# Clean-up of the quantised FFN's semaphore list and of the top-level program that runs the four phases

A Trainium2 kernel in raw Bass, reviewed for correctness before it was run.

## The reference

~~~python
import numpy as np
import jax
import jax.numpy as jnp
def _softmax(x, axis=-1):
    return jax.nn.softmax(x, axis=axis)
def _gelu(x):
    return jax.nn.gelu(x, approximate=True)
def _silu(x):
    return jax.nn.silu(x)
def _sigmoid(x):
    return jax.nn.sigmoid(x)
def _layernorm(x, axis=-1, eps=1e-05):
    m = jnp.mean(x, axis=axis, keepdims=True)
    v = jnp.var(x, axis=axis, keepdims=True)
    return (x - m) / jnp.sqrt(v + eps)
def _scatter_add(tgt, idx, src, axis=0):
    return tgt.at[idx].add(src)
def _segment_sum(src, seg, n):
    return jax.ops.segment_sum(src, seg, n)
kernel_name = 'mk_xattn_ffn_d2_seqx_r4_b618c0'
def setup_inputs(seed: int=0):
    np.random.seed(seed)
    _w = jnp.asarray
    def _rec_inputs():
        import jax
        import jax.numpy as jnp
        _rk = jax.random.key(seed)
        x = -0.0005146 + 1 * jax.random.normal(jax.random.fold_in(_rk, 1), (4, 1024, 256), jnp.float32)
        _lenS = 1024 - jax.random.randint(jax.random.fold_in(_rk, 7), (4,), 0, max(1, 1024 // 4) + 1, jnp.int32)
        _lenS2 = 77 - jax.random.randint(jax.random.fold_in(_rk, 8), (4,), 0, max(1, 77 // 4) + 1, jnp.int32)
        _ctx_768P = jax.random.normal(jax.random.fold_in(_rk, 11), (4, 16, 192), jnp.float32)
        _ctx_768c = jax.random.dirichlet(jax.random.fold_in(_rk, 511), 0.3 * jnp.ones((16,), jnp.float32), (4, 77))
        _ctx_768t = jnp.einsum('bsk,bkd->bsd', _ctx_768c, _ctx_768P)
        _ctx_768t = _ctx_768t * jax.lax.rsqrt(jnp.mean(jnp.square(_ctx_768t)) + 1e-12) * 0.953939
        ctx_768 = -0.00040386 + 0.999972 * (_ctx_768t + 0.3 * jax.random.normal(jax.random.fold_in(_rk, 611), (4, 77, 192), jnp.float32))
        _validS = jnp.arange(1024)[None, :] < _lenS[:, None]
        _validS2 = jnp.arange(77)[None, :] < _lenS2[:, None]
        _causal = jnp.tril(jnp.ones((1024, 1024), dtype=bool))
        mask_BxS2_bk0 = jnp.logical_not(jnp.broadcast_to(_validS2[:, :], (4, 77)))
        return (x, ctx_768, mask_BxS2_bk0)
    x, ctx_768, mask_BxS2_bk0 = _rec_inputs()
    def _L0_xattn_setup():
        import jax, jax.numpy as jnp
        import numpy as np
        DIM_IN, DIM_LAT, DIM_HEAD = (192, 256, 64)
        INNER = max(DIM_LAT, DIM_IN)
        HEADS = INNER // DIM_HEAD
        SCALE = DIM_HEAD ** (-0.5)
        RMS_EPS = 1e-08
        LN_EPS = 1e-05
        def layernorm(x, g, b):
            mu = jnp.mean(x, axis=-1, keepdims=True)
            var = jnp.mean((x - mu) ** 2, axis=-1, keepdims=True)
            return (x - mu) * jax.lax.rsqrt(var + LN_EPS) * g + b
        def rmsnorm(x, gamma):
            norm = jnp.sqrt(jnp.sum(x * x, axis=-1, keepdims=True)) * x.shape[-1] ** (-0.5)
            return x / jnp.maximum(norm, RMS_EPS) * gamma
        key = jax.random.key(seed)
        ks = jax.random.split(key, 12)
        b, n, m = (4, 1024, 128)
        x = jax.random.normal(ks[0], (b, n, DIM_IN), jnp.float32)
        latents = jax.random.normal(ks[1], (b, m, DIM_LAT), jnp.float32)
        mask = jax.random.randint(ks[2], (b, n), 0, 2).astype(bool)
        s = lambda k, sh, fan: jax.random.normal(k, sh, jnp.float32) * fan ** (-0.5)
        return {'x': x, 'latents': latents, 'mask': mask, 'ln_x_g': jnp.ones((DIM_IN,), jnp.float32), 'ln_x_b': jnp.zeros((DIM_IN,), jnp.float32), 'ln_l_g': jnp.ones((DIM_LAT,), jnp.float32), 'ln_l_b': jnp.zeros((DIM_LAT,), jnp.float32), 'qn_g': jnp.ones((DIM_HEAD,), jnp.float32), 'kn_g': jnp.ones((DIM_HEAD,), jnp.float32), 'Wq': s(ks[3], (INNER, DIM_LAT), DIM_LAT), 'Wkv': s(ks[4], (2 * INNER, DIM_IN), DIM_IN), 'Wlkv': s(ks[5], (2 * INNER, DIM_LAT), DIM_LAT), 'Wo': s(ks[6], (DIM_LAT, INNER), INNER), 'bo': jnp.zeros((DIM_LAT,), jnp.float32)}
    _L0_xattn_all = _L0_xattn_setup()
    _L0_xattn_in = {k: v for k, v in _L0_xattn_all.items() if k in ('ln_x_g', 'ln_x_b', 'ln_l_g', 'ln_l_b', 'qn_g', 'kn_g', 'Wq', 'Wkv', 'Wlkv', 'Wo', 'bo')}
    del _L0_xattn_all
    def _L0_ffn_setup():
        import jax, jax.numpy as jnp
        import numpy as np
        QMAX = 127.0
        def _ste_round(v):
            return v + jax.lax.stop_gradient(jnp.round(v) - v)
        def _act_fake_quant(x, clip_factor):
            scale = jax.nn.sigmoid(clip_factor) * jnp.max(jnp.abs(x)) / QMAX
            return jnp.clip(_ste_round(x / scale), -QMAX - 1.0, QMAX) * scale
        def _weight_fake_quant(w):
            scale = jnp.max(jnp.abs(w), axis=1, keepdims=True) / QMAX
            return jnp.clip(_ste_round(w / scale), -QMAX - 1.0, QMAX) * scale
        key = jax.random.key(seed)
        k1, k2, k3, k4 = jax.random.split(key, 4)
        B, S, H, I = (8, 2048, 256, 704)
        return {'x': jax.random.normal(k1, (B, S, H), dtype=jnp.float32), 'clip_x': jnp.full((1,), 4.0, dtype=jnp.float32), 'clip_down': jnp.full((1,), 4.0, dtype=jnp.float32), 'w_gate': jax.random.normal(k2, (I, H), dtype=jnp.float32) * 0.02, 'w_up': jax.random.normal(k3, (I, H), dtype=jnp.float32) * 0.02, 'w_down': jax.random.normal(k4, (H, I), dtype=jnp.float32) * 0.02}
    _L0_ffn_all = _L0_ffn_setup()
    _L0_ffn_in = {k: v for k, v in _L0_ffn_all.items() if k in ('clip_x', 'clip_down', 'w_gate', 'w_up', 'w_down')}
    del _L0_ffn_all
    def _L1_xattn_setup():
        import jax, jax.numpy as jnp
        import numpy as np
        NUM_HEADS = 16
        CLAMP = 10000.0
        key = jax.random.key(seed)
        ks = jax.random.split(key, 8)
        B, Nq, Nkv, Cq, Ckv = (4, 512, 512, 256, 192)
        s_q = 1.0 / np.sqrt(Cq)
        s_kv = 1.0 / np.sqrt(Ckv)
        return {'query': jax.random.normal(ks[0], (B, Nq, Cq), jnp.float32), 'key_value': jax.random.normal(ks[1], (B, Nkv, Ckv), jnp.float32), 'Wq': jax.random.normal(ks[2], (Cq, Cq), jnp.float32) * s_q, 'bq': jnp.zeros((Cq,), jnp.float32), 'Wk': jax.random.normal(ks[3], (Ckv, Cq), jnp.float32) * s_kv, 'bk': jnp.zeros((Cq,), jnp.float32), 'Wv': jax.random.normal(ks[4], (Ckv, Cq), jnp.float32) * s_kv, 'bv': jnp.zeros((Cq,), jnp.float32), 'Wo': jax.random.normal(ks[5], (Cq, Cq), jnp.float32) * s_q, 'bo': jnp.zeros((Cq,), jnp.float32)}
    _L1_xattn_all = _L1_xattn_setup()
    _L1_xattn_in = {k: v for k, v in _L1_xattn_all.items() if k in ('Wq', 'bq', 'Wk', 'bk', 'Wv', 'bv', 'Wo', 'bo')}
    del _L1_xattn_all
    def _L1_ffn_setup():
        import jax, jax.numpy as jnp
        import numpy as np
        MAX_THRESHOLD = 0.125
        key = jax.random.key(seed)
        ks = jax.random.split(key, 5)
        B, S, D, FF, E = (2, 512, 256, 1024, 8)
        sd = 1.0 / np.sqrt(D)
        sf = 1.0 / np.sqrt(FF)
        return {'inputs': jax.random.normal(ks[0], (B, S, D), dtype=jnp.float32), 'Wg': jax.random.normal(ks[1], (D, E), dtype=jnp.float32) * sd, 'bg': jnp.zeros((E,), dtype=jnp.float32), 'Wt': jax.random.normal(ks[2], (D, 1), dtype=jnp.float32) * sd, 'bt': jnp.zeros((1,), dtype=jnp.float32), 'W1': jax.random.normal(ks[3], (E, D, FF), dtype=jnp.float32) * sd, 'b1': jnp.zeros((E, FF), dtype=jnp.float32), 'W2': jax.random.normal(ks[4], (E, FF, D), dtype=jnp.float32) * sf, 'b2': jnp.zeros((E, D), dtype=jnp.float32)}
    _L1_ffn_all = _L1_ffn_setup()
    _L1_ffn_in = {k: v for k, v in _L1_ffn_all.items() if k in ('Wg', 'bg', 'Wt', 'bt', 'W1', 'b1', 'W2', 'b2')}
    del _L1_ffn_all
    return {'x': x, 'ctx_768': ctx_768, 'mask_BxS2_bk0': mask_BxS2_bk0, 'L0_xattn_ln_x_g': _L0_xattn_in['ln_x_g'], 'L0_xattn_ln_x_b': _L0_xattn_in['ln_x_b'], 'L0_xattn_ln_l_g': _L0_xattn_in['ln_l_g'], 'L0_xattn_ln_l_b': _L0_xattn_in['ln_l_b'], 'L0_xattn_qn_g': _L0_xattn_in['qn_g'], 'L0_xattn_kn_g': _L0_xattn_in['kn_g'], 'L0_xattn_Wq': _L0_xattn_in['Wq'], 'L0_xattn_Wkv': _L0_xattn_in['Wkv'], 'L0_xattn_Wlkv': _L0_xattn_in['Wlkv'], 'L0_xattn_Wo': _L0_xattn_in['Wo'], 'L0_xattn_bo': _L0_xattn_in['bo'], 'L0_ffn_clip_x': _L0_ffn_in['clip_x'], 'L0_ffn_clip_down': _L0_ffn_in['clip_down'], 'L0_ffn_w_gate': _L0_ffn_in['w_gate'], 'L0_ffn_w_up': _L0_ffn_in['w_up'], 'L0_ffn_w_down': _L0_ffn_in['w_down'], 'L1_xattn_Wq': _L1_xattn_in['Wq'], 'L1_xattn_bq': _L1_xattn_in['bq'], 'L1_xattn_Wk': _L1_xattn_in['Wk'], 'L1_xattn_bk': _L1_xattn_in['bk'], 'L1_xattn_Wv': _L1_xattn_in['Wv'], 'L1_xattn_bv': _L1_xattn_in['bv'], 'L1_xattn_Wo': _L1_xattn_in['Wo'], 'L1_xattn_bo': _L1_xattn_in['bo'], 'L1_ffn_Wg': _L1_ffn_in['Wg'], 'L1_ffn_bg': _L1_ffn_in['bg'], 'L1_ffn_Wt': _L1_ffn_in['Wt'], 'L1_ffn_bt': _L1_ffn_in['bt'], 'L1_ffn_W1': _L1_ffn_in['W1'], 'L1_ffn_b1': _L1_ffn_in['b1'], 'L1_ffn_W2': _L1_ffn_in['W2'], 'L1_ffn_b2': _L1_ffn_in['b2']}
def reference(x, ctx_768, mask_BxS2_bk0, L0_xattn_ln_x_g, L0_xattn_ln_x_b, L0_xattn_ln_l_g, L0_xattn_ln_l_b, L0_xattn_qn_g, L0_xattn_kn_g, L0_xattn_Wq, L0_xattn_Wkv, L0_xattn_Wlkv, L0_xattn_Wo, L0_xattn_bo, L0_ffn_clip_x, L0_ffn_clip_down, L0_ffn_w_gate, L0_ffn_w_up, L0_ffn_w_down, L1_xattn_Wq, L1_xattn_bq, L1_xattn_Wk, L1_xattn_bk, L1_xattn_Wv, L1_xattn_bv, L1_xattn_Wo, L1_xattn_bo, L1_ffn_Wg, L1_ffn_bg, L1_ffn_Wt, L1_ffn_bt, L1_ffn_W1, L1_ffn_b1, L1_ffn_W2, L1_ffn_b2):
    import jax
    import jax.numpy as jnp
    def _L0_xattn_ref(x, latents, mask, ln_x_g, ln_x_b, ln_l_g, ln_l_b, qn_g, kn_g, Wq, Wkv, Wlkv, Wo, bo):
        import jax, jax.numpy as jnp
        import numpy as np
        DIM_IN, DIM_LAT, DIM_HEAD = (192, 256, 64)
        INNER = max(DIM_LAT, DIM_IN)
        HEADS = INNER // DIM_HEAD
        SCALE = DIM_HEAD ** (-0.5)
        RMS_EPS = 1e-08
        LN_EPS = 1e-05
        def layernorm(x, g, b):
            mu = jnp.mean(x, axis=-1, keepdims=True)
            var = jnp.mean((x - mu) ** 2, axis=-1, keepdims=True)
            return (x - mu) * jax.lax.rsqrt(var + LN_EPS) * g + b
        def rmsnorm(x, gamma):
            norm = jnp.sqrt(jnp.sum(x * x, axis=-1, keepdims=True)) * x.shape[-1] ** (-0.5)
            return x / jnp.maximum(norm, RMS_EPS) * gamma
        b, n, _ = x.shape
        m = latents.shape[1]
        xn = layernorm(x, ln_x_g, ln_x_b)
        ln = layernorm(latents, ln_l_g, ln_l_b)
        q = ln @ Wq.T
        kv = jnp.concatenate([xn @ Wkv.T, ln @ Wlkv.T], axis=1)
        k, v = (kv[..., :INNER], kv[..., INNER:])
        split_heads = lambda t: t.reshape(t.shape[0], t.shape[1], HEADS, DIM_HEAD).transpose(0, 2, 1, 3)
        q, k, v = (split_heads(q), split_heads(k), split_heads(v))
        qn = rmsnorm(q, qn_g) * SCALE
        kn = rmsnorm(k, kn_g)
        attn = jnp.einsum('bhid,bhjd->bhij', qn, kn)
        full_mask = jnp.pad(mask, ((0, 0), (0, m)), constant_values=True)
        attn = jnp.where(full_mask[:, None, None, :], attn, -jnp.finfo(attn.dtype).max)
        attn = jax.nn.softmax(attn, axis=-1)
        out = jnp.einsum('bhij,bhjd->bhid', attn, v)
        out = out.transpose(0, 2, 1, 3).reshape(b, m, INNER)
        return out @ Wo.T + bo
    def _L0_ffn_ref(x, clip_x, clip_down, w_gate, w_up, w_down):
        import jax, jax.numpy as jnp
        import numpy as np
        QMAX = 127.0
        def _ste_round(v):
            return v + jax.lax.stop_gradient(jnp.round(v) - v)
        def _act_fake_quant(x, clip_factor):
            scale = jax.nn.sigmoid(clip_factor) * jnp.max(jnp.abs(x)) / QMAX
            return jnp.clip(_ste_round(x / scale), -QMAX - 1.0, QMAX) * scale
        def _weight_fake_quant(w):
            scale = jnp.max(jnp.abs(w), axis=1, keepdims=True) / QMAX
            return jnp.clip(_ste_round(w / scale), -QMAX - 1.0, QMAX) * scale
        xq = _act_fake_quant(x, clip_x[0])
        gate = jnp.einsum('bsh,ih->bsi', xq, _weight_fake_quant(w_gate))
        up = jnp.einsum('bsh,ih->bsi', xq, _weight_fake_quant(w_up))
        h = _act_fake_quant(jax.nn.silu(gate) * up, clip_down[0])
        return jnp.einsum('bsi,hi->bsh', h, _weight_fake_quant(w_down))
    def _L1_xattn_ref(query, key_value, Wq, bq, Wk, bk, Wv, bv, Wo, bo):
        import jax, jax.numpy as jnp
        import numpy as np
        NUM_HEADS = 16
        CLAMP = 10000.0
        B, Nq, Cq = query.shape
        Nkv = key_value.shape[1]
        H = NUM_HEADS
        D = Cq // H
        scale = D ** (-0.5)
        q = (query @ Wq + bq).reshape(B, Nq, H, D).transpose(0, 2, 1, 3)
        k = (key_value @ Wk + bk).reshape(B, Nkv, H, D).transpose(0, 2, 1, 3)
        v = (key_value @ Wv + bv).reshape(B, Nkv, H, D).transpose(0, 2, 1, 3)
        attn = jnp.einsum('bhqd,bhkd->bhqk', q, k) * scale
        attn = jnp.clip(attn, -CLAMP, CLAMP)
        attn = jax.nn.softmax(attn, axis=-1)
        attn = jnp.where(jnp.any(jnp.isnan(attn)), jnp.asarray(1.0 / Nkv, attn.dtype), attn)
        x = jnp.einsum('bhqk,bhkd->bqhd', attn, v).reshape(B, Nq, Cq)
        return x @ Wo + bo
    def _L1_ffn_ref(inputs, Wg, bg, Wt, bt, W1, b1, W2, b2):
        import jax, jax.numpy as jnp
        import numpy as np
        MAX_THRESHOLD = 0.125
        x = inputs.reshape(-1, inputs.shape[-1])
        gate = jax.nn.softmax(x @ Wg + bg, axis=-1)
        thr = jax.nn.sigmoid(x @ Wt + bt) * MAX_THRESHOLD
        adapted = gate - thr
        mask = (adapted >= 0).astype(x.dtype)
        w = adapted * mask
        s = jnp.sum(w, axis=-1, keepdims=True)
        s = jnp.where(s == 0, jnp.ones_like(s), s)
        w = w / s
        h = jax.nn.gelu(jnp.einsum('td,edf->etf', x, W1) + b1[:, None, :])
        eo = jnp.einsum('etf,efd->etd', h, W2) + b2[:, None, :]
        out = jnp.einsum('te,etd->td', w, eo)
        return out.reshape(inputs.shape)
    x = x + _L0_xattn_ref(ctx_768, _layernorm(x, axis=-1), mask_BxS2_bk0, L0_xattn_ln_x_g, L0_xattn_ln_x_b, L0_xattn_ln_l_g, L0_xattn_ln_l_b, L0_xattn_qn_g, L0_xattn_kn_g, L0_xattn_Wq, L0_xattn_Wkv, L0_xattn_Wlkv, L0_xattn_Wo, L0_xattn_bo)
    x = x + _L0_ffn_ref(_layernorm(x, axis=-1), L0_ffn_clip_x, L0_ffn_clip_down, L0_ffn_w_gate, L0_ffn_w_up, L0_ffn_w_down)
    x = x + _L1_xattn_ref(_layernorm(x, axis=-1), ctx_768, L1_xattn_Wq, L1_xattn_bq, L1_xattn_Wk, L1_xattn_bk, L1_xattn_Wv, L1_xattn_bv, L1_xattn_Wo, L1_xattn_bo)
    x = x + _L1_ffn_ref(_layernorm(x, axis=-1), L1_ffn_Wg, L1_ffn_bg, L1_ffn_Wt, L1_ffn_bt, L1_ffn_W1, L1_ffn_b1, L1_ffn_W2, L1_ffn_b2)
    return x
_drawn_inputs = setup_inputs
def setup_inputs(seed=0):
    import zlib
    import numpy as np
    out = dict(_drawn_inputs(seed))
    spreads = {'L0_xattn_ln_x_g': (1.0, 0.6),
     'L0_xattn_ln_x_b': (0.0, 0.8),
     'L0_xattn_ln_l_g': (1.0, 0.2),
     'L0_xattn_ln_l_b': (0.0, 0.1),
     'L0_xattn_qn_g': (1.0, 0.6),
     'L0_xattn_kn_g': (1.0, 0.6),
     'L0_xattn_bo': (0.0, 0.1),
     'L1_xattn_bq': (0.0, 0.359),
     'L1_xattn_bk': (0.0, 0.8),
     'L1_xattn_bv': (0.0, 0.1),
     'L1_xattn_bo': (0.0, 0.1),
     'L1_ffn_bg': (0.0, 0.1),
     'L1_ffn_b1': (0.0, 0.1),
     'L1_ffn_b2': (0.0, 0.1)}
    factors = {'L0_xattn_Wkv': 6.345}
    for name, (base, spread) in spreads.items():
        noise = np.random.default_rng([zlib.crc32(name.encode()), seed]).standard_normal(out[name].shape)
        drawn = base * np.exp(spread * noise) if base else spread * noise
        out[name] = jnp.asarray(drawn.astype(out[name].dtype))
    for name, factor in factors.items():
        out[name] = (out[name] * factor).astype(out[name].dtype)
    return out
~~~

## The kernel before

This version passed the check below.

Parts that the change does not touch are left out, as marked.

~~~python
from contextlib import ExitStack
import concourse.bass as bass
from concourse import mybir
F32 = mybir.dt.float32
F32R = mybir.dt.float32r
BF16 = mybir.dt.bfloat16
ALU = mybir.AluOpType
ACT = mybir.ActivationFunctionType
AX = mybir.AxisListType
RMAX = bass.bass_isa.ReduceOp.max
ds = bass.ds
P = 128
B, S, D = 4, 1024, 256
T = B * S // P
TB = S // P
KD = D // P
C, DC = 77, 192
DC1 = DC - P
H0, E0 = 4, 64
KOFF = 80
NKEY = KOFF + S
NK = 1 + TB
# ... lines 23 to 26 left out
HG = P // E1
NE, FF1 = 8, 1024
F1 = FF1 // P
CH = 512
TC = CH // P
NCH = B * S // CH
CLAMP = 10000.0
QMAX = 127.0
LN_EPS = 1e-5
MAGIC = 1.5 * 2.0 ** 23
MASKED = -1e30
MAX_THRESHOLD = 0.125
class Link:
    def __init__(self, eng, sem, base=0):
        self.eng, self.sem, self.base, self.n = eng, sem, base, 0
    def __call__(self, ins):
        ins.then_inc(self.sem, 1)
        self.n += 1
        self.eng.wait_ge(self.sem, self.base + self.n)
    def turn(self, base):
        self.base, self.n = base, 0
class Core:
    def __init__(self, nc, ctx):
        self.nc, self.ctx = nc, ctx
        self.psum = ctx.enter_context(nc.psum_tensor("psum", [P, 8, 512], F32))
        self.bank = [self.psum[:, i, :] for i in range(8)]
    def sb(self, name, shape, dt=F32, ctx=None):
        return (ctx or self.ctx).enter_context(self.nc.sbuf_tensor(name, shape, dt))
# ... lines 55 to 58 left out
    def sem(self, name):
        return self.ctx.enter_context(self.nc.semaphore(name))
# ... lines 61 to 67 left out
def norm_stats(dve, link, rows, ntiles, width, tile_of, mean, var, raw, tmp):
    for t in range(ntiles):
        dve.bn_stats(raw[0:rows, t, :], tile_of(t)).then_inc(link.sem, 1)
        link.n += 1
    dve.wait_ge(link.sem, link.base + link.n)
    col = lambda i: raw[0:rows, 0:ntiles, i]
    link(dve.tensor_tensor(tmp[0:rows, 0:ntiles], col(1), col(4), ALU.add))
# ... lines 75 to 93 left out
def setup(k, a, ctxc, ctx0):
# ... lines 95 to 146 left out
    s_ident = k.sem("s_ident")
    s_turned = k.sem("s_turned")
    s_hi = k.sem("s_hi")
    s_lo = k.sem("s_lo")
    s_dve = k.sem("s_dve0")
    s_pool = k.sem("s_pool0")
    s_var = k.sem("s_var0")
    NB = 4
    with nc.Block() as block:
# ... lines 156 to 180 left out
        def _(pool):
# ... lines 182 to 191 left out
            for b in range(B):
                pool.wait_ge(s_var, b + 2)
                rstd, var, tmp = (x[:, b * TB:(b + 1) * TB] for x in (k.rstd, k.var, k.bntmp))
                inverse_root(pool, link, rstd, var, mh)
                link(pool.tensor_tensor(var, var, rstd, ALU.mult))
                link(pool.tensor_tensor(var, var, rstd, ALU.mult))
                inverse_root(pool, link, tmp, var, mh)
                link(pool.tensor_tensor(rstd, rstd, tmp, ALU.mult))
        @block.scalar
        def _(act):
# ... lines 202 to 215 left out
        def _(dve):
            link = Link(dve, s_dve)
            dve.wait_ge(s_w, 5 * 16)
            norm_stats(dve, link, C, B, DC, lambda b: k.CT[0:C, b, :], k.cmean[0:C, :], k.cvar[0:C, :],
                       k.bnraw, k.bntmp)
            dve.sem_inc(s_var, 1)
            for j, (src, dst, i, at) in enumerate(jobs):
                dve.wait_ge(s_hi, j + 1)
# ... lines 224 to 236 left out
def latent_attention(k, ctx0):
    nc = k.nc
    ctx = ctx0
    sb = lambda name, shape, dt=F32: k.sb(name, shape, dt, ctx)
    N1 = NK
    Z = sb("Z", [P, 2, D])
# ... lines 243 to 246 left out
    VL = VL[:, 0:NK * H0 * (E0 + 2)].rearrange("p (k h e) -> p k h e", k=NK, h=H0)
    V, VH = k.sb_twice(("V", [P, NK, H0, E0 + 2], F32), ("VH", [P, NK, H0, E0 + 2], F32R), ctx)
    ss = sb("ss", [P, N1, 2 * H0])
    rn = sb("rn", [P, N1, 2 * H0])
    G = sb("G", [P, 2, 2 * H0, E0])
    SQ = G[:].rearrange("p u h e -> p u (h e)")
# ... lines 253 to 255 left out
    QA = sb("QA", [P, H0, S], F32R)
    QB = sb("QB", [P, H0, S], F32R)
    KA = sb("KA", [P, H0, NKEY], F32R)
    KB = sb("KB", [P, H0, NKEY], F32R)
    mx = sb("mx", [P, 2, C + 1])
    mcur = sb("mcur", [P, 1])
    PH = sb("PH", [P, 4, CH], F32R)
    PR = G[:].rearrange("p u h e -> p u (h e)")
    PL = [x[:, i].rearrange("p h a e -> p (h a e)") for x in (QAs, KAs) for i in range(2)]
    OU = sb("OU", [P, 2, 512])
    rden = sb("rden", [P, 2, TC])
    O = QK1[:].rearrange("p n h e -> p (n h e)").rearrange("p (t d) -> p t d", d=D)
    OS = lnS
    def QK(j):
        return QK1[:, j] if j < TB // 2 else QK2[:, j - TB // 2]
    names = ("z turned lnF split proj kept sq rnr rn G GF stacked kturned qturned kst qst "
             "mm mneg bturned bst sc ex pl plv vs av ou oturned on o2turned otf osplit yo xadd dve pool bo init").split()
    s = {n: k.sem(f"a_{n}") for n in names}
    bank = k.bank
    nq = S // CH
    NU = nq * NK
    NB = H0 * NU
    LAG = 3
# ... lines 279 to 297 left out
    with nc.Block() as block:
        @block.gpsimd
        def _(pool):
# ... lines 301 to 305 left out
            with pool.Fori(0, B) as b:
# ... lines 307 to 323 left out
                for i, (r, kt) in enumerate(((C, slice(0, 1)), (P, slice(1, NK)))):
                    v, vh, vl = (x[0:r, kt, :, 0:E0].rearrange("p k h e -> p (k h) e") for x in (V, VH, VL))
                    one = k.ones[0:r, 0:1].unsqueeze(2).broadcast_to([r, (1 if i == 0 else TB) * H0, E0])
                    pool.tensor_tensor(vl, v, one, ALU.mult).then_inc(link.sem, 1)
                    link.n += 1
                    if i == 0:
                        pool.memset(f32(VL[:, :, :, E0:E0 + 1]), 0.0).then_inc(link.sem, 1)
                        link.n += 1
                    pool.wait_ge(link.sem, link.base + link.n)
                    link(pool.tensor_tensor(vl, v, f32(vl), ALU.subtract))
                    link(pool.tensor_tensor(vh, v, one, ALU.mult))
                pool.sem_inc(s["vs"], 1)
                pool.wait_ge(s["z"], (b + 1) * N1)
                for t in range(TB):
# ... lines 338 to 343 left out
        def _(dve):
            link = Link(dve, s["dve"])
            dve.sem_inc(s["xadd"], 1)
            with dve.Fori(0, B) as b:
                link.turn(b * n_dve_turn)
                def z(j):
                    if j >= 2:
                        dve.wait_ge(s["turned"], b * N1 + j - 1)
                    if j < TB:
                        dve.tensor_scalar(Z[:, j % 2, :], k.X[:, ds(b * TB + j, 1), :].rearrange("p a d -> p (a d)"),
                                          k.mean[:, ds(b * TB + j, 1)], k.rstd[:, ds(b * TB + j, 1)],
                                          ALU.subtract, ALU.mult).then_inc(s["z"], 1)
                    else:
# ... lines 357 to 369 left out
                for j in range(N1):
# ... lines 371 to 375 left out
                    for rows, kk in parts:
                        link(dve.tensor_copy(lnS["hi"][rows, j % 2, kk, 0:w], lnF[rows, j % 2, kk, 0:w]))
                        link(dve.tensor_tensor(lnS["lo"][rows, j % 2, kk, 0:w], lnF[rows, j % 2, kk, 0:w],
                                               f32(lnS["hi"][rows, j % 2, kk, 0:w]), ALU.subtract))
                    dve.sem_inc(s["split"], 1)
                    if j + 2 < N1:
                        z(j + 2)
# ... lines 383 to 529 left out
        def _(pe):
            with pe.Fori(0, B) as b:
# ... lines 532 to 543 left out
                for j in range(N1):
# ... lines 545 to 550 left out
                    for out, c0, c1 in ((bank[2 + j % 2], 0, 512), (bank[4 + j % 2], 512, 768)):
                        W = k.WL
# ... lines 553 to 677 left out
                                i = pe.matmul(bank[2 + u][:, 0:D], OS[x][:, u, kk, :], k.WO[y][:, kk, :],
                                              start=m == 0, stop=m == 5)
                                m += 1
                        i.then_inc(s["yo"], 1)
n_dve_turn = (TB * 3 + 5) + (TB * 2 + 1) + H0 * TB + H0 * (S // CH)
def z_chunk(k, dve, Zbuf, n, sem):
    for t in range(TC):
        i = dve.tensor_scalar(Zbuf[:, t, :], k.X[:, ds(n * TC + t, 1), :].rearrange("p a d -> p (a d)"),
                              k.mean[:, ds(n * TC + t, 1)], k.rstd[:, ds(n * TC + t, 1)],
                              ALU.subtract, ALU.mult)
    i.then_inc(sem, 1)
def turn_chunk(k, pe, Zbuf, b0, sem):
    for kk in range(KD):
        for t in range(TC):
            i = pe.transpose(k.bank[b0 + kk][:, t * P:(t + 1) * P], Zbuf[:, t, kk * P:(kk + 1) * P], k.ident[:])
    i.then_inc(sem, 1)
def round_clip(dve, link, t, inverse):
    link(dve.tensor_scalar(t, t, inverse, MAGIC, ALU.mult, ALU.add))
    return dve.tensor_scalar(t, t, MAGIC + QMAX, MAGIC - QMAX - 1.0, ALU.min, ALU.max)
def quantised_ffn(k, a, ctx):
    nc = k.nc
    sb = lambda name, shape, dt=F32: k.sb(name, shape, dt, ctx)
    bank = k.bank
    yT = sb("yT", [P, KD, B * S])
    xq = sb("xq", [P, KD, B * S], BF16)
    H = sb("H", [P, J0, B * S])
    Hq = xq[:].rearrange("p k t -> p (k t)")[:, 0:2 * J0 * CH].rearrange("p (u j t) -> p u j t", u=2, j=J0)
    Zc = sb("Zc", [P, 2, TC, D])
    SG = yT[:, 0, 0:3 * CH].rearrange("p (u t) -> p u t", u=3)
    wgq = sb("wgq", [P, KD, J0 * P], BF16)
    wuq = sb("wuq", [P, KD, J0 * P], BF16)
    wdq = sb("wdq", [P, J0, D], BF16)
    wm = sb("wm", [P, 2 * J0 + 2])
    wr = sb("wr", [P, 2 * J0 + 2])
    cs = sb("cs", [P, 2 * J0])
    sbc = sb("sbc", [P, D])
    ymax = sb("ymax", [P, NCH])
    hmax = sb("hmax", [P, NCH * J0])
    sc = sb("sc", [P, 16])
    rg = H[:, 0, 0:J0 * D].rearrange("p (j d) -> p j d", d=D)
    ru = H[:, 1, 0:J0 * D].rearrange("p (j d) -> p j d", d=D)
    rd = H[:, 2, 0:2 * FF0].rearrange("p (j d) -> p j d", d=FF0)
    diag = H[:, 3, 0:2 * P].rearrange("p (c q) -> p c q", c=2)
    nj = J0 - 1
    rows = lambda j: P if j < nj else LAST0
    s = {n: k.sem(f"f_{n}") for n in ("padded w clip stat rstd wint diag sbc wturned wkept z zt yt ymaxed ymaxall sig scaled "
                                      "rounded whole gate silu up hmaxed hmaxall hround hwhole down y added "
                                      "dve pool").split()}
    jobs = []
    for i, (r, dst) in enumerate(((rg, wgq), (ru, wuq))):
        for j in range(J0):
            for kk in range(KD):
                jobs.append((i * J0 + j, r[0:rows(j), j, kk * P:(kk + 1) * P], dst[:, kk, j * P:j * P + rows(j)]))
    for c in range(2):
        for j in range(J0):
            jobs.append((2 * J0 + c, rd[:, c, j * P:j * P + rows(j)], wdq[0:rows(j), j, c * P:(c + 1) * P]))
    NJ = len(jobs)
    with nc.Block() as block:
        @block.sync
        def _(sp):
            for r, name in ((rg, "L0_ffn_w_gate"), (ru, "L0_ffn_w_up")):
                sp.dma_start(r[:, 0:nj, :], a[name][0:nj * P, :].rearrange("(j p) d -> p j d", p=P))\
                    .then_inc(s["w"], 16)
                sp.dma_start(r[0:LAST0, nj, :], a[name][nj * P:FF0, :]).then_inc(s["w"], 16)
            sp.dma_start(rd, a["L0_ffn_w_down"].rearrange("(c p) f -> p c f", p=P)).then_inc(s["w"], 16)
            sp.dma_start(sc[:, 0:1], row_on_all(a["L0_ffn_clip_x"])).then_inc(s["clip"], 16)
            sp.dma_start(sc[:, 1:2], row_on_all(a["L0_ffn_clip_down"])).then_inc(s["clip"], 16)
        @block.gpsimd
        def _(pool):
            link = Link(pool, s["pool"])
            pool.sem_inc(s["added"], 2)
            link(pool.memset(wgq[:, :, FF0:], 0.0))
            link(pool.memset(wuq[:, :, FF0:], 0.0))
            pool.memset(wdq[:, nj, :], 0.0).then_inc(s["padded"], 1)
            for b in range(B):
                x_rstd(k, pool, link, s["stat"], s["rstd"], b)
            pool.wait_ge(s["ymaxed"], NCH + 1)
            pool.partition_all_reduce(sc[:, 5:6], sc[:, 4:5], P, RMAX).then_inc(s["ymaxall"], 1)
            pool.wait_ge(s["hmaxed"], NCH * J0 + 1)
            pool.partition_all_reduce(sc[:, 9:10], sc[:, 8:9], P, RMAX).then_inc(s["hmaxall"], 1)
            with pool.Fori(0, NCH // 2) as i:
                for u in range(2):
                    n = i * 2 + u
                    pool.wait_ge(s["y"], n + 1 + 2)
                    xt = k.X[:, ds(n * TC, TC), :]
                    pool.tensor_tensor(xt, xt, Zc[:, u], ALU.add).then_inc(s["added"], 1)
            pool.wait_ge(s["added"], NCH + 2)
        @block.vector
        def _(dve):
            link = Link(dve, s["dve"])
            dve.sem_inc(s["up"], 3)
            dve.sem_inc(s["y"], 2)
            for b in range(B):
                x_stats(k, dve, link, s["stat"], b)
            link(dve.memset(wm[:], 1.0))
            def z(n):
                dve.wait_ge(s["rstd"], n // 2 + 1)
                if n >= 2:
                    dve.wait_ge(s["zt"], n - 1)
                z_chunk(k, dve, Zc[:, n % 2], n, s["z"])
            z(0)
            z(1)
            dve.wait_ge(s["w"], 5 * 16)
            for i, r in enumerate((rg, ru)):
                link(dve.tensor_reduce(wm[:, i * J0:i * J0 + nj], r[:, 0:nj, :], AX.X, ALU.max,
                                       apply_absolute_value=True))
                link(dve.tensor_reduce(wm[0:LAST0, i * J0 + nj:i * J0 + J0], r[0:LAST0, nj:J0, :], AX.X, ALU.max,
                                       apply_absolute_value=True))
            link(dve.tensor_reduce(wm[:, 2 * J0:], rd, AX.X, ALU.max, apply_absolute_value=True))
            link(dve.tensor_scalar(wm[:], wm[:], 1.0 / QMAX, None, ALU.mult))
            link(dve.reciprocal(wr[:], wm[:]))
            ws = [(r[0:rows(j), j, :], i * J0 + j) for i, r in enumerate((rg, ru)) for j in range(J0)]
            ws += [(rd[:, c, :], 2 * J0 + c) for c in range(2)]
            for i, (w, c) in enumerate(ws):
                if i % 2 == 0 and i // 2 + 2 < NCH:
                    z(i // 2 + 2)
                r = w.shape[0]
                link(round_clip(dve, link, w, wr[0:r, c:c + 1]))
                dve.tensor_scalar(w, w, -MAGIC, None, ALU.add).then_inc(s["wint"], 1)
            for c in range(2):
                dve.tensor_scalar(diag[:, c, :], k.ident[:], wm[:, 2 * J0 + c:2 * J0 + c + 1], None, ALU.mult)\
                    .then_inc(s["diag"], 1)
            for n in range(NCH):
                dve.wait_ge(s["yt"], n + 1)
                dve.tensor_reduce(ymax[:, n:n + 1], yT[:, :, n * CH:(n + 1) * CH], AX.XY, ALU.max,
                                  apply_absolute_value=True).then_inc(s["ymaxed"], 1)
            dve.wait_ge(s["sbc"], 1)
            link(dve.tensor_copy(sbc[:], bank[7][:, 0:D]))
            dve.wait_ge(s["ymaxed"], NCH)
            dve.tensor_reduce(sc[:, 4:5], ymax[:], AX.X, ALU.max).then_inc(s["ymaxed"], 1)
            dve.wait_ge(s["sig"], 1)
            link(dve.tensor_scalar(sc[:, 2:4], sc[:, 2:4], 1.0, None, ALU.add))
            link(dve.reciprocal(sc[:, 2:4], sc[:, 2:4]))
            link(dve.tensor_scalar(sc[:, 2:4], sc[:, 2:4], 1.0 / QMAX, None, ALU.mult))
            dve.wait_ge(s["ymaxall"], 1)
            link(dve.tensor_tensor(sc[:, 6:7], sc[:, 5:6], sc[:, 2:3], ALU.mult))
            link(dve.reciprocal(sc[:, 7:8], sc[:, 6:7]))
            link(dve.tensor_scalar(cs[:], wm[:, 0:2 * J0], sc[:, 6:7], None, ALU.mult))
            dve.sem_inc(s["scaled"], 1)
            for n in range(NCH):
                round_clip(dve, link, yT[:, :, n * CH:(n + 1) * CH], sc[:, 7:8]).then_inc(s["rounded"], 1)
            def h_max(i, j):
                dve.wait_ge(s["up"], i * J0 + j + 1 + 3)
                dve.tensor_reduce(hmax[:, ds(i * J0 + j, 1)], H[:, j, ds(i * CH, CH)], AX.X, ALU.max,
                                  apply_absolute_value=True).then_inc(s["hmaxed"], 1)
            with dve.Fori(0, NCH) as i:
                for j in range(J0):
                    dve.wait_ge(s["gate"], i * J0 + j + 1)
                    dve.wait_ge(s["silu"], i * J0 + j + 1)
                    dve.scalar_tensor_tensor(H[:, j, ds(i * CH, CH)], bank[3 + j % 3][:],
                                             cs[:, J0 + j:J0 + j + 1], SG[:, j % 3, :], ALU.mult, ALU.mult)\
                        .then_inc(s["up"], 1)
                    if j:
                        h_max(i, j - 1)
                h_max(i, J0 - 1)
            dve.wait_ge(s["hmaxed"], NCH * J0)
            dve.tensor_reduce(sc[:, 8:9], hmax[:], AX.X, ALU.max).then_inc(s["hmaxed"], 1)
            dve.wait_ge(s["hmaxall"], 1)
            link(dve.tensor_tensor(sc[:, 10:11], sc[:, 9:10], sc[:, 3:4], ALU.mult))
            link(dve.reciprocal(sc[:, 11:12], sc[:, 10:11]))
            link(dve.tensor_scalar(sbc[:], sbc[:], sc[:, 10:11], None, ALU.mult))
            def round_h(n):
                round_clip(dve, link, H[:, :, ds(n * CH, CH)], sc[:, 11:12]).then_inc(s["hround"], 1)
            def scale_out(n, u):
                dve.wait_ge(s["down"], n + 1 + 2)
                dve.wait_ge(s["added"], n + 1)
                dve.tensor_tensor(Zc[:, u], k.psum[:, 4 * u:4 * u + 4, 0:D],
                                  sbc[:].unsqueeze(1).broadcast_to([P, TC, D]), ALU.mult).then_inc(s["y"], 1)
            round_h(0)
            round_h(1)
            base = link.n
            with dve.Fori(0, NCH // 2 - 1) as i:
                link.turn(i * 2 + base)
                for u in range(2):
                    round_h(i * 2 + u + 2)
                    scale_out(i * 2 + u, u)
                assert link.n == 2
            for n in (NCH - 2, NCH - 1):
                scale_out(n, n % 2)
        @block.scalar
        def _(act):
            act.wait_ge(s["clip"], 2 * 16)
            act.activation(sc[:, 2:4], sc[:, 0:2], ACT.Exp, scale=-1.0).then_inc(s["sig"], 1)
            for n in range(NCH):
                act.wait_ge(s["zt"], n + 1)
                b0 = 2 * (n % 2)
                act.activation(yT[:, :, n * CH:(n + 1) * CH], k.psum[:, b0:b0 + 2, :], ACT.Copy).then_inc(s["yt"], 1)
            act.wait_ge(s["padded"], 1)
            for j, (_, src, dst) in enumerate(jobs):
                act.wait_ge(s["wturned"], j + 1)
                m, n = src.shape[1], src.shape[0]
                act.activation(dst, bank[j % 4][0:m, 0:n], ACT.Copy).then_inc(s["wkept"], 1)
            for n in range(NCH):
                act.wait_ge(s["rounded"], n + 1)
                act.activation(xq[:, :, n * CH:(n + 1) * CH], yT[:, :, n * CH:(n + 1) * CH], ACT.Copy, bias=-MAGIC)\
                    .then_inc(s["whole"], 1)
            act.wait_ge(s["whole"], NCH)
            act.sem_inc(k.s_taken, 1)
            with act.Fori(0, NCH) as i:
                for j in range(J0):
# ... lines 878 to 890 left out
        def _(pe):
            pe.sem_inc(s["down"], 2)
            for n in range(NCH):
                pe.wait_ge(s["z"], n + 1)
                if n >= 2:
                    pe.wait_ge(s["yt"], n - 1)
                turn_chunk(k, pe, Zc[:, n % 2], 2 * (n % 2), s["zt"])
            pe.wait_ge(s["yt"], NCH)
            for j, (made, src, dst) in enumerate(jobs):
                pe.wait_ge(s["wint"], made + 1)
                if j >= 4:
                    pe.wait_ge(s["wkept"], j - 3)
                m, n = src.shape[1], src.shape[0]
                pe.transpose(bank[j % 4][0:m, 0:n], src, k.ident[0:n, 0:n]).then_inc(s["wturned"], 1)
            pe.wait_ge(s["diag"], 2)
            for c in range(2):
                i = pe.matmul(bank[7][:, c * P:(c + 1) * P], k.ones[:], diag[:, c, :], start=True, stop=True)
            i.then_inc(s["sbc"], 1)
            pe.wait_ge(s["wkept"], NJ)
            with pe.Fori(0, NCH) as i:
                pe.wait_ge(s["whole"], i + 1)
# ... lines 912 to 929 left out
def context_attention(k, a, ctx):
# ... lines 931 to 933 left out
    NG = H1 // HG
    GW = HG * C
    HW = GW // 2
    EW = 32
    AG = P // EW
    VW = E1 + 2
    W = {n: {x: sb(f"W{n}_{x}", [P, KD, D], F32R) for x in ("hi", "lo")} for n in "qkvo"}
# ... lines 941 to 945 left out
    KM = {x: sb(f"KM_{x}", [P, 2, NG, GW], F32R) for x in ("hi", "lo")}
    V1 = sb("V1", [P, B, H1, VW])
    Vc = sb("Vc", [P, H1, EW])
    ZD = sb("ZD", [P, TC, D])
# ... lines 950 to 952 left out
    PS = sb("PS", [P, 2 * TC, H1 * C])
# ... lines 954 to 956 left out
    VM = PS[:, 5, 0:B * KD * P].rearrange("p (b k q) -> p b k q", b=B, k=KD)
    VD = PS[:, 6, 0:B * D].rearrange("p (b d) -> p b d", b=B)
    cC = PS[:, 7, 0:P]
    PT = sb("PT", [P, 2, CH])
    OU = sb("OU1", [P, AG, CH])
    rd = sb("rd1", [P, TC, H1])
    OO = ZD
    oS = {x: sb(f"oS_{x}", [P, TC, KD, P], F32R) for x in ("hi", "lo")}
    DL = sb("DL", [P, T, D])
    FB = sb("FB", [P, B, D])
# ... lines 967 to 969 left out
    BATCHES = (0, 2, 1, 3)
    obank = [bank[i] for i in (7, 6, 4, 5)]
    s = {n: k.sem(f"d_{n}") for n in ("w small stat rstd wsplit hm kps kf ksplit km vps v1 mean meank fb fbk z zt zhi zlo "
                                      "qps qf qs sc clip mx sub ex vc pt pta ptv av ou ot on o2 ohi olo yo dl naned nanall "
                                      "sel added dve pool").split()}
    with nc.Block() as block:
# ... lines 976 to 990 left out
        def _(pool):
# ... lines 992 to 1000 left out
            pool.memset(acc[:], 0.0).then_inc(s["hm"], 1)
            x_rstd(k, pool, link, s["stat"], s["rstd"], 0)
            pool.wait_ge(s["v1"], B)
            def less_max(n, u):
# ... lines 1005 to 1015 left out
            def batch_k(b):
                for x in ("hi", "lo"):
                    for g in range(NG):
                        link(pool.tensor_tensor(
                            KM[x][:, ds(b % 2, 1), g, :].rearrange("p a (h c) -> p (a h) c", c=C),
                            f32(kS[x][:, g, ds(b * C, C)]).unsqueeze(1).broadcast_to([P, HG, C]),
                            hm[:].unsqueeze(2).broadcast_to([P, HG, C]), ALU.mult))
                pool.sem_inc(s["km"], 1)
            pool.wait_ge(s["ksplit"], 1)
            batch_k(0)
            for b in range(1, B):
                x_rstd(k, pool, link, s["stat"], s["rstd"], b)
            less_max(0, 0)
            base = link.n
# ... lines 1030 to 1045 left out
        def _(dve):
# ... lines 1047 to 1050 left out
            for n in "kvqo":
                for r, kk in ((P, 0), (DC1 if n in "kv" else P, 1)):
                    link(dve.tensor_copy(W[n]["hi"][0:r, kk, :], raw[n][0:r, kk, :]))
                    dve.tensor_tensor(W[n]["lo"][0:r, kk, :], raw[n][0:r, kk, :], f32(W[n]["hi"][0:r, kk, :]),
                                      ALU.subtract).then_inc(s["wsplit"], 1)
            x_stats(k, dve, link, s["stat"], 0)
            for g in range(NG):
                dve.wait_ge(s["kf"], g + 1)
                link(dve.tensor_copy(kS["hi"][:, g, :], kF[:, g, :]))
                link(dve.tensor_tensor(kS["lo"][:, g, :], kF[:, g, :], f32(kS["hi"][:, g, :]), ALU.subtract))
            dve.sem_inc(s["ksplit"], 1)
            for b in range(B):
                dve.wait_ge(s["vps"], b + 1)
# ... lines 1064 to 1072 left out
            def stage_z(n):
                if type(n) is not int or n > 0:
                    dve.wait_ge(s["zt"], n)
                z_chunk(k, dve, ZD, n, s["z"])
            def split_z(n):
# ... lines 1078 to 1086 left out
            def scores(n, u, t, nb):
                for g in range(NG):
# ... lines 1089 to 1091 left out
                    dve.tensor_scalar(PS[:, u * TC + t, g * GW:(g + 1) * GW].rearrange("p (a c) -> p a c", a=2),
                                      k.psum[:, 2:4, 0:HW], CLAMP, -CLAMP, ALU.min, ALU.max).then_inc(s["clip"], 1)
                if nb is not None:
                    head(nb, t * 4 + 3)
                dve.wait_ge(s["clip"], n * TC * NG + t * NG + NG)
                dve.tensor_reduce(m1[:, u * TC + t, :], PS[:, u * TC + t, :].rearrange("p (h c) -> p h c", c=C),
                                  AX.X, ALU.max).then_inc(s["mx"], 1)
# ... lines 1099 to 1112 left out
            def turn(na, ua, nb, nx):
# ... lines 1114 to 1130 left out
                if nb is not None:
                    for t in range(TC):
                        keep_out(nb, t)
            dve.wait_ge(s["rstd"], 1)
            stage_z(0)
            split_z(0)
            x_stats(k, dve, link, s["stat"], 1)
            x_stats(k, dve, link, s["stat"], 2)
            split_q(0)
            x_stats(k, dve, link, s["stat"], 3)
            turn(0, 0, None, 1)
            dve.wait_ge(s["rstd"], B)
            base = link.n
            with dve.Fori(0, B - 1) as i:
# ... lines 1145 to 1168 left out
        def _(act):
# ... lines 1170 to 1176 left out
            def split_z(n):
                act.wait_ge(s["zt"], n + 1)
                act.activation(zS["hi"][:], k.psum[:, 0:2, :], ACT.Copy).then_inc(s["zhi"], 1)
            def keep_q(n):
# ... lines 1181 to 1226 left out
        def _(pe):
            PAIRS = (("hi", "hi"), ("hi", "lo"), ("lo", "hi"))
# ... lines 1229 to 1262 left out
            pe.wait_ge(s["wsplit"], 8)
            pe.sem_inc(s["ou"], 1)
            pe.sem_inc(s["dl"], 1)
            def turn_z(n):
                pe.wait_ge(s["z"], n + 1)
                if type(n) is not int or n > 0:
                    pe.wait_ge(s["qf"], n * KD)
                turn_chunk(k, pe, ZD, 0, s["zt"])
            def project(n):
                pe.wait_ge(s["zlo"], n + 1)
# ... lines 1273 to 1280 left out
            def scores(n, b, t, g):
                pe.wait_ge(s["qs"], n + 1)
                pe.wait_ge(s["km"], b + 1)
                if type(n) is not int or n + t + g > 0:
                    pe.wait_ge(s["clip"], n * TC * NG + t * NG + g)
                for c in range(2):
                    m = 0
# ... lines 1288 to 1360 left out
def routed_ffn(k, a, ctx):
# ... lines 1362 to 1364 left out
    NL = NE + 2
# ... lines 1366 to 1376 left out
    L = sb("L", [P, T, NL])
# ... lines 1378 to 1380 left out
    ZE = sb("ZE", [P, 2, TC, D])
    LAG = 2
    GT = hF
    b2 = ZE[:].rearrange("p u t d -> p (u t d)").rearrange("p (e d) -> p e d", e=NE)
    s = {n: k.sem(f"e_{n}") for n in ("small stat rstd pad wg z zt zhi zlo gps gt gtt lk routed b2 biased "
                                      "raw rawfree w mm1 h hs mm2 acc dve pool").split()}
    PAIRS = (("hi", "hi"), ("hi", "lo"), ("lo", "hi"))
    with nc.Block() as block:
# ... lines 1389 to 1409 left out
        def _(pool):
            link = Link(pool, s["pool"])
            pool.memset(Wg[:, :, NE + 1:NL], 0.0).then_inc(s["pad"], 1)
            pool.memset(bg[:], 0.0).then_inc(s["pad"], 1)
            pool.sem_inc(s["rawfree"], 1)
            def split_expert(e, u):
                for i, W in enumerate((W1, W2)):
                    hi, lo = (W[x][:, u].rearrange("p c f -> p (c f)") for x in ("hi", "lo"))
                    if type(e) is int and e == 0:
                        for b in (2 * i, 2 * i + 1):
                            x_rstd(k, pool, link, s["stat"], s["rstd"], b)
                    pool.wait_ge(s["raw"], (e * 2 + i + 1) * 16)
                    if i == 0:
# ... lines 1423 to 1427 left out
                    pool.wait_ge(s["w"], e * 2 + i + 1)
                    pool.sem_inc(s["rawfree"], 1)
            pool.wait_ge(s["small"], 5 * 16)
            split_expert(0, 0)
# ... lines 1432 to 1438 left out
        def _(dve):
            link = Link(dve, s["dve"])
            dve.sem_inc(s["acc"], 2 * NCH * TC)
            dve.sem_inc(s["hs"], 2)
            x_stats(k, dve, link, s["stat"], 0)
            dve.wait_ge(s["small"], 5 * 16)
            dve.wait_ge(s["pad"], 2)
            link(dve.tensor_copy(WgS["hi"][:], Wg[:]))
            dve.tensor_tensor(WgS["lo"][:], Wg[:], f32(WgS["hi"][:]), ALU.subtract).then_inc(s["wg"], 1)
            dve.wait_ge(s["rstd"], 1)
            z_chunk(k, dve, ZE[:, 0], 0, s["z"])
            z_chunk(k, dve, ZE[:, 1], 1, s["z"])
            x_stats(k, dve, link, s["stat"], 1)
            def keep_logits(n):
                dve.wait_ge(s["gtt"], n + 1)
                dve.tensor_copy(L[:, n * TC:(n + 1) * TC, :],
                                bank[6 + n % 2][:, 0:TC * NL].rearrange("p (t e) -> p t e", e=NL)).then_inc(s["lk"], 1)
            for n in range(NCH):
# ... lines 1457 to 1461 left out
                if n + 2 < NCH:
                    dve.wait_ge(s["rstd"], (n + 2) // 2 + 1)
                    z_chunk(k, dve, ZE[:, n % 2], n + 2, s["z"])
                if n % 2 and (n + 3) // 2 < B:
                    x_stats(k, dve, link, s["stat"], (n + 3) // 2)
                if n >= 1:
                    keep_logits(n - 1)
# ... lines 1469 to 1473 left out
            link(dve.tensor_tensor(g, g, on_all(r1), ALU.subtract))
            dve.sem_inc(s["routed"], 1)
            dve.wait_ge(s["gt"], NCH + 1)
            link(dve.tensor_reduce(r1[:], g, AX.X, ALU.add))
# ... lines 1478 to 1534 left out
        def _(act):
            act.sem_inc(s["h"], 4)
            act.wait_ge(s["small"], 5 * 16)
            for n in range(NCH + 1):
                if n < NCH:
                    act.wait_ge(s["zt"], n + 1)
                    b0 = 2 * (n % 2)
                    act.activation(zT["hi"][:, :, n * CH:(n + 1) * CH], k.psum[:, b0:b0 + 2, :], ACT.Copy)\
# ... lines 1543 to 1565 left out
        def _(pe):
            pe.wait_ge(s["wg"], 1)
            def turn(n):
                pe.wait_ge(s["z"], n + 1)
                if n >= 2:
                    pe.wait_ge(s["zlo"], n - 1)
                turn_chunk(k, pe, ZE[:, n % 2], 2 * (n % 2), s["zt"])
            def route(n):
                pe.wait_ge(s["zlo"], n + 1)
# ... lines 1575 to 1611 left out
            def down(n, f, u):
                pe.wait_ge(s["hs"], n * F1 + f + 1 + 2)
                for t in range(TC):
                    if f == 0:
                        pe.wait_ge(s["acc"], n * TC + t + 1 - TC + 2 * NCH * TC)
                    m = 0
                    for x, y in PAIRS:
                        i = pe.matmul(bank[t][:, 0:D], hS[x][:, f % 4, t * P:(t + 1) * P], W2[y][:, u, f, :],
                                      start=f == 0 and m == 0, stop=f == F1 - 1 and m == 2)
                        m += 1
                i.then_inc(s["mm2"], 1)
            def chunk(e, c, u, after):
                n = e * NCH + c
                for f in range(F1):
                    if f + LAG < F1:
                        up(n, e, c, f + LAG, u)
                    elif after is not None:
                        up(n + 1, after[0], after[1], f + LAG - F1, after[2])
                    down(n, f, u)
            pe.sem_inc(s["mm2"], 4)
            for f in range(LAG):
                up(0, 0, 0, f, 0)
            def expert(e, u, last=False):
                with pe.Fori(0, NCH - 1) as c:
                    chunk(e, c, u, (e, c + 1, u))
                chunk(e, NCH - 1, u, None if last else (e + 1, 0, 1 - u))
            with pe.Fori(0, NE // 2 - 1) as i:
                expert(i * 2, 0)
                expert(i * 2 + 1, 1)
            expert(NE - 2, 0)
            expert(NE - 1, 1, last=True)
_INS = ['x', 'ctx_768', 'mask_BxS2_bk0', 'L0_xattn_ln_x_g', 'L0_xattn_ln_x_b', 'L0_xattn_ln_l_g', 'L0_xattn_ln_l_b',
        'L0_xattn_qn_g', 'L0_xattn_kn_g', 'L0_xattn_Wq', 'L0_xattn_Wkv', 'L0_xattn_Wlkv', 'L0_xattn_Wo', 'L0_xattn_bo',
        'L0_ffn_clip_x', 'L0_ffn_clip_down', 'L0_ffn_w_gate', 'L0_ffn_w_up', 'L0_ffn_w_down', 'L1_xattn_Wq',
        'L1_xattn_bq', 'L1_xattn_Wk', 'L1_xattn_bk', 'L1_xattn_Wv', 'L1_xattn_bv', 'L1_xattn_Wo', 'L1_xattn_bo',
        'L1_ffn_Wg', 'L1_ffn_bg', 'L1_ffn_Wt', 'L1_ffn_bt', 'L1_ffn_W1', 'L1_ffn_b1', 'L1_ffn_W2', 'L1_ffn_b2']
def store(k, out):
    nc = k.nc
    with nc.Block() as block:
        @block.sync
        def _(sp):
            ov = out.rearrange("b (t p) n -> p (b t) n", p=P)
            for b in range(B):
                sp.dma_start(ov[:, b * TB:(b + 1) * TB, :], k.X[:, b * TB:(b + 1) * TB, :]).then_inc(k.s_store, 16)
            sp.wait_ge(k.s_store, B * 16)
def program(nc, a, out, phases=4):
    with ExitStack() as ctx:
        k = Core(nc, ctx)
        with ExitStack() as ctxc:
            with ExitStack() as ctx0:
                setup(k, a, ctxc, ctx0)
                latent_attention(k, ctx0)
            if phases >= 2:
                with ExitStack() as ctx1:
                    quantised_ffn(k, a, ctx1)
            if phases >= 3:
                with ExitStack() as ctx2:
                    context_attention(k, a, ctx2)
        if phases >= 4:
            with ExitStack() as ctx3:
                routed_ffn(k, a, ctx3)
        store(k, out)
def kernel(**inputs):
    import numpy as _np
    import concourse.bacc as _bacc
    from concourse import mybir as _mybir
    from concourse.bass_utils import run_bass_kernel_spmd as _run
    nc = _bacc.Bacc("TRN2", target_bir_lowering=False, num_devices=1)
    arrays, args = {}, {}
    for name in _INS:
        a = _np.ascontiguousarray(inputs[name])
        arrays[f"in_{name}_dram"] = a
        args[name] = nc.dram_tensor(f"in_{name}_dram", a.shape, _mybir.dt.from_np(a.dtype), kind="ExternalInput").ap()
    out = nc.dram_tensor("out_0_dram", (B, S, D), _mybir.dt.float32, kind="ExternalOutput").ap()
    program(nc, args, out)
    r = _run(nc, [arrays], core_ids=[0])
    return r.results[0]["out_0_dram"]
~~~

## The change

The change removes a semaphore of the quantised FFN, `scaled`, together with the Vector increment that raised it, because the chain through `rounded` and `whole` already tells Scalar that the scales are ready. It also drops the `phases` switch from `program`, so the four phases always run. The nested stacks that hold each phase's SBUF keep their order and lifetimes and get plainer names.

~~~diff
--- before.py
+++ after.py
@@ -719,9 +719,9 @@
     rd = H[:, 2, 0:2 * FF0].rearrange("p (j d) -> p j d", d=FF0)
     diag = H[:, 3, 0:2 * P].rearrange("p (c q) -> p c q", c=2)
     nj = J0 - 1
     rows = lambda j: P if j < nj else LAST0
-    s = {n: k.sem(f"f_{n}") for n in ("padded w clip stat rstd wint diag sbc wturned wkept z zt yt ymaxed ymaxall sig scaled "
+    s = {n: k.sem(f"f_{n}") for n in ("padded w clip stat rstd wint diag sbc wturned wkept z zt yt ymaxed ymaxall sig "
                                       "rounded whole gate silu up hmaxed hmaxall hround hwhole down y added "
                                       "dve pool").split()}
     jobs = []
     for i, (r, dst) in enumerate(((rg, wgq), (ru, wuq))):
@@ -812,9 +812,8 @@
             dve.wait_ge(s["ymaxall"], 1)
             link(dve.tensor_tensor(sc[:, 6:7], sc[:, 5:6], sc[:, 2:3], ALU.mult))
             link(dve.reciprocal(sc[:, 7:8], sc[:, 6:7]))
             link(dve.tensor_scalar(cs[:], wm[:, 0:2 * J0], sc[:, 6:7], None, ALU.mult))
-            dve.sem_inc(s["scaled"], 1)
             for n in range(NCH):
                 round_clip(dve, link, yT[:, :, n * CH:(n + 1) * CH], sc[:, 7:8]).then_inc(s["rounded"], 1)
             def h_max(i, j):
                 dve.wait_ge(s["up"], i * J0 + j + 1 + 3)
@@ -1653,24 +1652,21 @@
             ov = out.rearrange("b (t p) n -> p (b t) n", p=P)
             for b in range(B):
                 sp.dma_start(ov[:, b * TB:(b + 1) * TB, :], k.X[:, b * TB:(b + 1) * TB, :]).then_inc(k.s_store, 16)
             sp.wait_ge(k.s_store, B * 16)
-def program(nc, a, out, phases=4):
+def program(nc, a, out):
     with ExitStack() as ctx:
         k = Core(nc, ctx)
-        with ExitStack() as ctxc:
-            with ExitStack() as ctx0:
-                setup(k, a, ctxc, ctx0)
-                latent_attention(k, ctx0)
-            if phases >= 2:
-                with ExitStack() as ctx1:
-                    quantised_ffn(k, a, ctx1)
-            if phases >= 3:
-                with ExitStack() as ctx2:
-                    context_attention(k, a, ctx2)
-        if phases >= 4:
-            with ExitStack() as ctx3:
-                routed_ffn(k, a, ctx3)
+        with ExitStack() as context_room:
+            with ExitStack() as room:
+                setup(k, a, context_room, room)
+                latent_attention(k, room)
+            with ExitStack() as room:
+                quantised_ffn(k, a, room)
+            with ExitStack() as room:
+                context_attention(k, a, room)
+        with ExitStack() as room:
+            routed_ffn(k, a, room)
         store(k, out)
 def kernel(**inputs):
     import numpy as _np
     import concourse.bacc as _bacc
~~~

## The check

The check is the build for the chip, then a run in the instruction-level simulator with its race detector on. The run must end, and the outputs must be finite and agree with the reference within bounds. The ways it can end:

A. it passes
B. a data race: two accesses to the same memory (SBUF, PSUM or DRAM) that nothing orders, a PSUM bank conflict among them
C. a semaphore race: a wait that different increments can meet, or an increment or clear that is not ordered with a wait and can change what the wait sees
D. deadlock or hang: instructions wait on each other for ever, whether the build finds the cycle, the simulator stops, or the run times out
E. NaN or inf turns up in an output or on the way
F. wrong values: finite, but they differ from the reference by more than the check allows
G. a read of memory that was never written or still holds another tile's data, or an access out of bounds
H. the build refuses the kernel: no space, an operand or instruction that the hardware rules do not allow, or a check of the builder such as low-precision accumulation
I. the chip stops the program with an error

## The review, before the run

**`scaled`: was anyone waiting on it?** The dictionary `s` is local to `quantised_ffn`, so only that function can use the name. Its Sync, Pool and Vector bodies are shown whole, and none of them waits on it. PE is shown up to `pe.wait_ge(s["whole"], i + 1)` and Scalar up to the start of its gate loop.

A wait on `scaled` in the hidden lines would now raise a KeyError while the kernel is traced. The natural place for such a wait is just before `with act.Fori(0, NCH) as i:`. What stands there is `act.wait_ge(s["whole"], NCH)` and `act.sem_inc(k.s_taken, 1)`. The hidden Scalar loop (13 lines) and PE lines (18 lines) are the only places not closed by shown code, so they deserve the least trust.

**Is `cs` still ordered without it?**
- Vector writes `cs` with `link(dve.tensor_scalar(cs[:], ...))`. `Link` attaches the increment to the instruction and then makes Vector wait for the count, so Vector goes on only after `cs` has landed.
- Only then does it issue the eight `round_clip(...).then_inc(s["rounded"], 1)`, with NCH = 4096/512 = 8.
- Scalar waits for `rounded` 1 to 8, raises `whole` eight times, then waits for `whole` = 8 before its gate loop. Any gate activation that uses `cs[:, j:j+1]` as a scale therefore runs after `cs` is complete.
- Vector reads the up half itself in `scalar_tensor_tensor(..., cs[:, J0 + j:J0 + j + 1], ...)`. The Trainium skill's VectorE page says same-engine program order does not make a scalar operand safe. The link wait does.

**`sc[:, 6:7]` and `sc[:, 7:8]`.** Both are written through `link`, so the first `round_clip` cannot read a stale inverse. The removed increment stood after the last link wait and protected neither. The wait after `cs` now falls directly before a `tensor_scalar`, the same shape as the preceding link pairs.

**Counts.** `sem_inc(s["scaled"], 1)` never touched `link.n`, so `base = link.n` and `link.turn(i * 2 + base)` are unchanged, and `assert link.n == 2` still holds per trip. The other sums are unchanged:
- `hmaxed` reaches 48 (J0 = 6), then 49, which Pool waits for.
- `up` starts at 3, and `y`, `down` and `added` start at 2 or are pre-raised as before.

**Semaphore list.** The adjacent string literals still join with a space: `"... ymaxall sig "` followed by `"rounded ..."`. The names do not fuse. The phase now takes 30 semaphores instead of 31. Later ones may get other numbers, but they are addressed by handle, and demand on the 256 goes down.

**`program`.** The default was `phases=4`, and `kernel` calls `program(nc, args, out)`, so every removed `if` was true.
- `setup(k, a, context_room, room)` passes the stacks in the old order (ctxc, ctx0).
- `room` closes after `latent_attention`. Two fresh stacks follow for the FFN and the context attention, inside `context_room`.
- `context_room` closes before `routed_ffn`, as `ctxc` did.
- Rebinding `room` is safe, because each `with` keeps the exit of its own object, and the visible `sb` lambdas capture the phase function's parameter, not the caller's name.
- SBUF addresses, peak use and tensor reuse across phases are therefore the same. `store` still runs after all phases, with `k.X` held by `Core`.

**PSUM, shapes, dtypes, numerics.** No bank, access pattern, matmul flag or arithmetic instruction changes. Aliases such as `SG` on `yT` and `Hq` on `xq` keep their guards, so values equal those of the version that passed.

**Race detector.** The removed increment had no visible waiter, and each ordering it could have given is present through `rounded` and `whole`.

Chances: A 96%, B 1%, C 0.5%, D 0.5%, E 0.2%, F 0.4%, G 0.2%, H 1%, I 0.2%.

Forecast: A

## The result

The version passed the check.

## Which parts matter

Each of these was run through the same check:

- the change without its part at lines 723 to 723 (from `s = {n: k.sem(f"f_{n}") for n in ("padded w clip stat rstd wint diag s`) of the kernel before: passed the check
- the change without its part at lines 1657 to 1672 (from `def program(nc, a, out, phases=4):`) of the kernel before: passed the check

## Why

**The removed increment had no waiter.** Both runs that carry the shortened semaphore list passed: the full change and the change without the `program` part. In each, a remaining `s["scaled"]` would be a missing dictionary key and would stop the kernel while it is traced. Neither stopped, so no use of the name is left in what was traced, including the Scalar and PE lines left out of the listing.

The run that puts the old list back has the semaphore but no increment. A wait on it for 1 could never be met there, and that run also ended and passed. The increment therefore fed nothing.

**`cs` is ordered by an older chain.** In code order:

- Vector writes it with `link(dve.tensor_scalar(cs[:], wm[:, 0:2 * J0], sc[:, 6:7], None, ALU.mult))`. `Link.__call__` puts an increment on that instruction and makes Vector wait for the count.
- After that wait, Vector issues the rounding loop. Its last instruction per chunk carries `.then_inc(s["rounded"], 1)`, eight times, since NCH = 4096 / 512 = 8.
- Scalar waits for `rounded` at n + 1, takes `MAGIC` off again into `xq` and raises `whole`. Before its gate loop it holds at `act.wait_ge(s["whole"], NCH)`.

Whatever Scalar reads of `cs` in that loop comes after the write. Vector's own read, `cs[:, J0 + j:J0 + j + 1]` in `scalar_tensor_tensor`, is covered by the link wait. The Trainium skill's page "VectorE: DVE Perf Modes" reports stale scalar operands between two consecutive Vector instructions without a semaphore. Here the sixteen instructions of the rounding loop also stand between the write and this read, so the two are not consecutive; the wait gives the order without leaning on that distance.

**The inverse scale keeps its guard.** `sc[:, 7:8]` is written through `link` before `cs`, so the first `round_clip` reads a finished value. The deleted line stood after all of these waits and guarded none of them.

**Counts do not move.** `dve.sem_inc(s["scaled"], 1)` did not touch `link.n`. So `base = link.n`, `link.turn(i * 2 + base)` and `assert link.n == 2` see the same numbers. The phase's list falls from 31 semaphores to 30.

**`program` does the same work.** With `phases=4` as default and `program(nc, args, out)` as the call, every removed condition was true. The stacks close in the old order: the first phase's room, then the FFN's, then the context attention's, then `context_room`, before `routed_ffn` opens its own. Rebinding `room` is harmless, because each `with` closes the object it entered. The run with the old `program` passed too, so the semaphore part passes under either form.

**Slips that would have broken it (not run).**

- Dropping the name but keeping the increment would fail with a missing key at trace time.
- Moving the `cs` line below the rounding loop would take it out from under `whole`. The first Scalar reads of `cs` would then have nothing in the printed code to order them.
- Indenting the FFN inside the first `room` would keep the latent attention's buffers allocated beside the FFN's, and could run out of SBUF.

**Not settled.** The runs do not show what the Scalar gate loop reads from `cs`. They show only that the order present is enough for the race detector and for the values. No run removes the `rounded`/`whole` chain or the link wait, so that these carry the order comes from reading the code.

## On a chip

No chip run is shown. By the code, the deletion leaves every semaphore wait before a use of `cs` in place, so nothing in it makes chip order depend on timing more than before; the version before is shown only to have passed the same check. Whether the sums come out within bounds on silicon rests on nothing shown.

## The review in hindsight

The forecast was right. The deciding step was the trace of `cs` from `link(dve.tensor_scalar(cs[:], ...))` through `rounded` to `act.wait_ge(s["whole"], NCH)`. It shows the removed increment to be redundant rather than merely unseen.

The review also named the one thing it could not close, a use of `scaled` in lines left out, and said how that would appear: "A wait on `scaled` in the hidden lines would now raise a KeyError". Two passing runs with the name gone close that point.

Its arithmetic agrees with the code: 31 to 30 semaphores, `hmaxed` at 48 and then 49, and the old order of the stacks. The sentence about a gate activation using `cs[:, j:j+1]` as a scale describes an instruction not printed, so it is a guess about the reader. The ordering argument does not need it, because the wait stands before the whole loop. There is no real flaw.

## What to carry to other kernels

When a semaphore is deleted, find what it ordered, and follow another completion-backed chain from the same write to each reader. Check that the write is waited for before the first increment of that chain, or that this increment sits on the write itself or, where the write is a compute instruction, on a later compute instruction of the same engine, or on or behind an explicit drain of that engine that follows the write. Where semaphores are looked up by name in a dictionary, removing the name as well makes a forgotten use in code that is traced fail at that point. When a top-level driver is regrouped, compare the order in which the stacks open and close, since that decides which buffers are alive together.
